# A change to a kernel

A Trainium2 kernel in Tile. Each change is traced through the code before it is run; then its result is given, and at the end why.

## The inputs

From the reference program:

~~~python
kernel_name = 'mk_adaln_d1_jaxref_r8_b2aa2c'
~~~

The reference program's inputs, by name, type and shape:

~~~text
L0_attn_x: float32 [32, 256, 128]
L0_attn_W_qkv: float32 [3072, 128]
L0_attn_b_qkv: float32 [3072]
L0_attn_W_o: float32 [128, 1024]
L0_attn_b_o: float32 [128]
L0_ffn_gate_weight: float32 [32, 128]
L0_ffn_gate_bias: float32 [32]
L0_ffn_w_gate: float32 [32, 128, 64]
L0_ffn_w_up: float32 [32, 128, 64]
L0_ffn_w_down: float32 [32, 64, 128]
L0_ffn_shared_w_gate: float32 [128, 64]
L0_ffn_shared_w_up: float32 [128, 64]
L0_ffn_shared_w_down: float32 [64, 128]
L0_ffn_anchor_w_gate: float32 [16, 128, 32]
L0_ffn_anchor_w_up: float32 [16, 128, 32]
L0_ffn_anchor_w_down: float32 [16, 32, 128]
L0_c: float32 [32, 128]
L0_wmod: float32 [128, 768]
~~~

## The kernel

This version passes the check below. Parts that the changes do not touch are left out, as marked.

~~~python
from contextlib import ExitStack
import concourse.bass as bass
import concourse.tile as tile
from concourse import mybir
from concourse._compat import with_exitstack
from concourse.masks import make_identity
F32 = mybir.dt.float32
U32 = mybir.dt.uint32
AF = mybir.ActivationFunctionType
ALU = mybir.AluOpType
AX = mybir.AxisListType
PSUM = bass.MemoryType.PSUM
DRAM = bass.MemoryType.DRAM
P = 128
B, S, D = 32, 256, 128
H, DH = 16, 64
E, EI = 32, 64
NG = 4
# ... lines 19 to 22 left out
CH = 512
NT = CH // P
BPC = CH // S
BLK = 32
NCH = B * S // CH
NP = H // 2
# ... lines 29 to 35 left out
LISTS = 2 * B * S // CH + NG - 1
# ... lines 37 to 41 left out
OWN = 16
ROW = D + (NG - 1) * GW + OWN
# ... lines 44 to 69 left out
):
# ... lines 71 to 74 left out
    const = ctx.enter_context(tc.tile_pool(name="const", bufs=1))
    wpool = ctx.enter_context(tc.tile_pool(name="weights", bufs=1))
    keep = ctx.enter_context(tc.tile_pool(name="keep", bufs=1))
# ... lines 78 to 82 left out
    rt = ctx.enter_context(tc.tile_pool(name="route", bufs=1))
    rowp = ctx.enter_context(tc.tile_pool(name="rows", bufs=3))
    until_experts = ctx.enter_context(ExitStack())
    early = until_experts.enter_context(tc.tile_pool(name="early", bufs=1))
# ... lines 87 to 95 left out
    bqk_sb = load("bqk_sb", [P, 2, NP], b_qk.rearrange("c p t -> p c t"), nc.scalar)
    wqkv_sb = early.tile([P, 3, H * DH], F32, tag="wqkv_sb", name="wqkv_sb")
# ... lines 98 to 106 left out
    bv_sb = load("bv_sb", [P, H * DH], b_v.partition_broadcast(P), nc.sync)
    load_qkv(0, 2, 2 * P, H * DH, nc.sync)
    load_qkv(2, 3, CH, H * DH, nc.sync)
    wo_sb = load("wo_sb", [P, NP, D], w_o.rearrange("(t p) m -> p t m", p=P), nc.sync)
    gw_sb = load("gw_sb", [P, E], gate_w, nc.sync, wpool)
# ... lines 112 to 138 left out
    for blk, rows, base in ((0, slice(0, P), 0), (2, slice(0, DH), -DH), (2, slice(DH, P), 0)):
# ... lines 140 to 149 left out
    before = const.tile([P, NG, NG], F32, tag="before", name="before")
# ... lines 151 to 155 left out
    behind = const.tile([P, P], F32, tag="behind", name="behind")
# ... lines 157 to 161 left out
    ones = const.tile([P, P], F32, tag="ones", name="ones")
    nc.gpsimd.memset(ones, 1.0)
    first = const.tile([P, 1], F32, tag="first", name="first")
# ... lines 165 to 191 left out
    BLANKS = (NG * SPAN + CH) // CH
    def write_blank(i):
        nc.sync.dma_start(
            out=rows_d[i * CH : (i + 1) * CH].rearrange("(p i) f -> p i f", i=NT), in_=blank
        )
    negbq = const.tile([P, NP], F32, tag="negbq", name="negbq")
# ... lines 198 to 206 left out
    score_banks = [[score_bank(f"psc_{b}_{h}") for h in range(2)] for b in range(BPC)]
# ... lines 208 to 210 left out
    with tc.tile_pool(name="mod", bufs=1) as mp, tc.tile_pool(
        name="mod_ps", bufs=1, space=PSUM
    ) as mps:
        TPB = NT // BPC
# ... lines 215 to 246 left out
        for b in range(BPC):
            part = slice(b * TPB, (b + 1) * TPB)
# ... lines 249 to 253 left out
            shift, scale = (pmb[:, b, j].unsqueeze(1).to_broadcast([P, TPB, D]) for j in (0, 1))
# ... lines 255 to 271 left out
        nc.vector.scalar_tensor_tensor(mod[:, 4:7:2, :], sgn, -1.0, g, ALU.add, ALU.mult)
# ... lines 273 to 275 left out
        nc.gpsimd.tensor_scalar(rr0, ss0, 1.0 / D, RMS_EPS, ALU.mult, ALU.add)
# ... lines 277 to 281 left out
        nc.vector.tensor_scalar_mul(negbq, bqk_sb[:, 0, :], -1.0)
    x1_all, h2_all = [], []
    for c in range(NCH):
        x1_all.append(keep.tile([P, NT, D], F32, tag=f"x1_{c}", name=f"x1_{c}"))
        h2_all.append(keep.tile([P, CH], F32, tag=f"h2_{c}", name=f"h2_{c}"))
    NS = NCH * NP
    LAG = 2
    HALF = NP // 2
    kept = const.tile([P, len(LEVELS), NG], F32, tag="kept", name="kept")
    with ExitStack() as actx:
        qk = until_experts.enter_context(tc.tile_pool(name="qk", bufs=3))
        vp = until_experts.enter_context(tc.tile_pool(name="v", bufs=2))
        st = until_experts.enter_context(tc.tile_pool(name="st", bufs=LAG + 2))
        vsp = until_experts.enter_context(tc.tile_pool(name="vs", bufs=2))
# ... lines 296 to 304 stand in the diff
        step_of = {}
        def by_batch(row):
            return row.unsqueeze(2).to_broadcast([P, BPC, TPB, D])
        def tokens(t):
            return t.rearrange("p (b i) d -> p b i d", b=BPC)
        def rsqrt(src, eps, name):
            e = small.tile([P, NT], F32, tag="rs_in", name=f"{name}_in")
# ... lines 312 to 325 left out
        def normalized(src, mv, name):
            r = rsqrt(mv[:, :, 1], LN_EPS, name)
            nm = small.tile([P, NT], F32, tag="nm", name=f"{name}_nm")
            nc.gpsimd.tensor_tensor(nm, mv[:, :, 0], r, ALU.mult)
# ... lines 330 to 337 left out
        def modulated(dst, h, mb):
            for out_, op, j in ((h, ALU.mult, 1), (dst, ALU.add, 0)):
                for b in range(BPC):
                    part = slice(b * TPB, (b + 1) * TPB)
# ... lines 342 to 381 left out
        def norm1_squares(c, half):
            if half == 0:
                chunk[c]["ss"] = small.tile([P, NT], F32, tag="ss", name=f"ss_{c}")
            for i in range(half * NT // 2, (half + 1) * NT // 2):
                sq = ln.tile([P, D], F32, tag="sq", name=f"sq_{c}_{i}")
# ... lines 387 to 389 left out
        def norm1_scale(c):
            h = chunk[c]["h"]
            ms = small.tile([P, NT], F32, tag="ms", name=f"ms_{c}")
            nc.gpsimd.tensor_scalar_mul(ms, chunk[c].pop("ss"), 1.0 / D)
# ... lines 394 to 396 left out
        def norm1_turn(c):
            n_t = nt_pool.tile([P, CH], F32, tag="n_t", name=f"n_t_{c}")
            nc.vector.transpose(n_t, chunk[c].pop("hb"))
            chunk[c]["n"] = n_t
        def norm1_send(c):
            chunk[c]["hb"] = through_dram(chunk[c].pop("h"), "xhln1", f"ln1_{c}")
        def in_halves(ps, a, b, start=True, stop=True, exchanged=False):
            for h in range(2):
                r = slice(h * DH, (h + 1) * DH)
                to = slice((1 - h) * DH, (2 - h) * DH) if exchanged else r
                nc.tensor.matmul(ps[to], a[:, r], b, start=start, stop=stop)
        def values(h2, i):
# ... lines 409 to 415 stand in the diff
            )
            return lambda: nc.vector.tensor_add(
                step_of["v", h2][:, i, :], pv, bv_sb[:, j * CH : (j + 1) * CH]
# ... lines 419 to 425 stand in the diff
            return lambda: nc.vector.tensor_scalar(
                q, pq, -1.0, negbq[:, t : t + 1], ALU.mult, ALU.add
# ... lines 428 to 434 stand in the diff
            return lambda: nc.scalar.activation(
                k, pk, AF.Identity, bias=bqk_sb[:, 1, t : t + 1]
            )
        def score_products(s):
            q, k = step_of.pop(("q", s)), step_of.pop(("k", s))
            ps = []
            for b in range(BPC):
                o = b * S
                pb = score_banks[b]
                for n in range(S // DH):
                    half = (0, 1, 1, 0)[n]
                    for h in range(2):
                        r = slice(h * DH, (h + 1) * DH)
                        nc.tensor.matmul(
                            pb[h][
                                half * DH : (half + 1) * DH,
                                n // 2 * P + n * DH : n // 2 * P + S,
                            ],
                            k[r, o + n * DH : o + (n + 1) * DH],
                            q[r, o + n * DH : o + S],
# ... lines 455 to 457 left out
                ps.append(pb)
            step_of["ps", s] = ps
            step_of["spare"] = ps[1][1][:, 3 * P :]
            step_of["e", s] = [[None, None] for _ in range(BPC)]
            step_of["mn", s] = st.tile([P, BPC, 2, 2], F32, tag="mn", name=f"mn_{s}")
            step_of["sm", s] = st.tile([P, BPC, 2, 2], F32, tag="sm", name=f"sm_{s}")
        def lowest(s, b, h):
            ps, mn = step_of["ps", s][b][h], step_of["mn", s]
            e = sp.tile([P, 3 * P], F32, tag="e", name=f"e_{s}_{b}_{h}")
            step_of["e", s][b][h] = e
            for kb in range(2):
                cols = slice(0, 2 * P) if kb == 0 else slice(2 * P, 3 * P)
                nc.vector.tensor_tensor_reduce(
                    e[:, cols], ps[:, cols], mask[:, cols], 1.0, 3e38,
                    ALU.add, ALU.min, mn[:, b, kb, h : h + 1],
                )
        def exponential(s, b, h):
            e, mn, sm = step_of["e", s][b][h], step_of["mn", s], step_of["sm", s]
            for kb in range(2):
                cols = slice(0, 2 * P) if kb == 0 else slice(2 * P, 3 * P)
                nc.scalar.activation(
                    e[:, cols], e[:, cols], AF.Exp, bias=mn[:, b, kb, h : h + 1], scale=-1.0,
                    accum_out=sm[:, b, kb, h : h + 1],
                )
        def inverse_sums(s):
            sm = step_of.pop(("sm", s))
# ... lines 484 to 487 left out
            step_of["rc", s] = rc
        def scaled_values(s):
            c, t = divmod(s, NP)
            vt, rc = step_of["v", s // HALF], step_of.pop(("rc", s))
            vs = vsp.tile([P, BPC * 2, 2, DH], F32, tag="vs", name=f"vs_{s}")
            col = (t % HALF) * P
            for b in range(BPC):
                nc.gpsimd.tensor_tensor(
                    vs[:, 2 * b : 2 * b + 2],
                    vt[:, 2 * b : 2 * b + 2, col : col + P].rearrange(
                        "p k (h d) -> p k h d", h=2
                    ),
                    rc[:, b].unsqueeze(3).to_broadcast([P, 2, 2, DH]),
                    ALU.mult,
                )
# ... lines 503 to 509 stand in the diff
                    for h in range(2):
                        e = es[b][h]
                        nc.tensor.matmul(
                            pav[h * DH : (h + 1) * DH, o + kb * P : o + S],
                            vs[:, 2 * b + kb, h, :],
                            e[:, 0 : 2 * P] if kb == 0 else e[:, 2 * P : 3 * P],
# ... lines 516 to 518 left out
            step_of["pav", s] = pav
        def heads_out(s):
            z = zp.tile([P, CH], F32, tag="z", name=f"z_{s}")
            nc.scalar.copy(z, step_of.pop(("pav", s)))
            step_of["z", s] = z
        def project(s):
            c, t = divmod(s, NP)
            if t == 0:
                chunk[c]["po"] = ps_wo.tile([P, NT, D], F32, tag="po", name=f"po_{c}")
            z = step_of.pop(("z", s))
            for i in range(NT):
                in_halves(
# ... lines 531 to 536 stand in the diff
        def rest_bias(c):
            x = tokens(chunk[c]["x"])
            for b in range(BPC):
                nc.gpsimd.tensor_tensor(
                    x[:, b], x[:, b], by_batch(chunk[c]["mg"][:, :, 1, :])[:, b], ALU.add
                )
        def rest_gate(c):
            o_t = ln.tile([P, NT, D], F32, tag="o_t", name=f"o_t_{c}")
            mg = chunk[c].pop("mg")
            for b in range(BPC):
                nc.vector.tensor_tensor(
                    tokens(o_t)[:, b], tokens(chunk[c]["po"])[:, b],
                    by_batch(mg[:, :, 0, :])[:, b], ALU.mult,
                )
            chunk[c]["o_t"] = o_t
        def rest_sum(c):
            nc.vector.tensor_add(x1_all[c], chunk[c].pop("x"), chunk[c].pop("o_t"))
        def norm2_moments(c):
            chunk[c]["st2"] = moments(x1_all[c], f"ln2_{c}")
        def norm2_aggregate(c):
            chunk[c]["mv2"] = aggregate(chunk[c].pop("st2"), f"ln2_{c}")
        def norm2_normalize(c):
            chunk[c]["xh"] = normalized(x1_all[c], chunk[c].pop("mv2"), f"ln2_{c}")
        def norm2_modulate(c):
            rows = rowp.tile([P, NT, ROW], F32, tag="rows", name=f"rows_{c}")
            nc.gpsimd.memset(rows[:, :, D + NG * GW :], 0.0)
            modulated(rows[:, :, 0:D], chunk[c].pop("xh"), chunk[c].pop("mb2"))
            chunk[c]["rows"] = rows
        def norm2_turn(c):
            nc.vector.transpose(h2_all[c], chunk[c].pop("hb2"))
        def norm2_send(c):
            chunk[c]["hb2"] = through_dram(chunk[c]["rows"][:, :, 0:D], "xhln2", f"ln2_{c}")
        def t_(shape, tag, c, dt=F32):
            return rt.tile([P, *shape], dt, tag=tag, name=f"{tag}_{c}")
        def spare(name):
            if "spare" in step_of:
                return step_of["spare"]
            return score_bank(name, (P, P))
        def route_logits(c):
            h2 = h2_all[c]
            pl = spare(f"pl_{c}").rearrange("p (i e) -> p i e", e=E)
            for i in range(NT):
                in_halves(pl[:, i, :], h2[:, i * P : (i + 1) * P], gw_sb)
# ... lines 580 to 585 stand in the diff
            chunk[c]["sig"] = sig
        def route_pairs(c):
            sc = t_([NT, E], "scb", c)
            nc.vector.tensor_add(sc, chunk[c]["sig"], gb_sb.unsqueeze(1).to_broadcast([P, NT, E]))
            scg = sc.rearrange("p t (g e) -> p (t g) e", g=NG)
            n = EPG // 2
            hi, lo = t_([NT * NG, n], "hi0", c), t_([NT * NG, n], "lo0", c)
# ... lines 593 to 595 left out
        def route_merge(c, n):
            hi, lo = chunk[c]["hi"], chunk[c]["lo"]
            hi2, lo2 = t_([NT * NG, n], f"hi{n}", c), t_([NT * NG, n], f"lo{n}", c)
            mid = t_([NT * NG, n], f"mid{n}", c)
# ... lines 600 to 604 left out
        def route_groups(c):
            hi, lo = chunk[c].pop("hi"), chunk[c].pop("lo")
            gs = t_([NT, NG], "gs", c)
# ... lines 608 to 622 left out
        def route_mask(c):
# ... lines 624 to 626 left out
            gm, gp = t_([NT, NG], "gm", c), t_([NT, NG], "gp", c)
            nc.vector.tensor_single_scalar(gm, rank, 2.0, ALU.is_lt)
            nc.vector.tensor_scalar(gp, rank, 2.0, -BIG, ALU.is_ge, ALU.mult)
            mk = t_([NT, E + 8], "mk", c)
            nc.gpsimd.memset(mk[:, :, E:], FILL)
            nc.vector.tensor_tensor(
                mk[:, :, 0:E].rearrange("p t (g e) -> p t g e", g=NG),
                scg.rearrange("p (t g) e -> p t g e", g=NG),
                gp.unsqueeze(3).to_broadcast([P, NT, NG, EPG]),
                ALU.add,
            )
            chunk[c].update(mk=mk, gm=gm, gp=gp)
        counts = {}
        def new_counts(c):
            counts[c] = rt.tile([P, NT + 1, NG], F32, tag="cnt", name=f"cnt_{c}", bufs=2)
            return counts[c]
        def route_counts(c):
            cnt, gm = counts[c], chunk[c]["gm"]
            for i in range(NT):
                nc.gpsimd.tensor_tensor(cnt[:, i + 1, :], cnt[:, i, :], gm[:, i, :], ALU.add)
        def route_ranks(c):
            cnt, gm = counts.pop(c), chunk[c]["gm"]
            pr = spare(f"pr_{c}")[:, 0 : (NT + 1) * NG].rearrange("p (i g) -> p i g", g=NG)
            in_halves(
                pr.rearrange("p i g -> p (i g)"), ones, cnt.rearrange("p i g -> p (i g)"),
                stop=False,
            )
            in_halves(
                pr[:, 0:NT, :].rearrange("p i g -> p (i g)"), behind,
                gm.rearrange("p i g -> p (i g)"), start=False,
# ... lines 657 to 662 stand in the diff
                nc.gpsimd.tensor_tensor(
                    kept[:, LEVELS.index(c), :], at[:, NT, :], origin, ALU.subtract
                )
            chunk[c]["at"] = at
        def route_place(c):
            gm, gp, at = (chunk[c].pop(k) for k in ("gm", "gp", "at"))
            hi = t_([NT, NG], "at_hi", c)
            ab = t_([2, NT], "ab", c)
            at = at[:, 0:NT, :]
            nc.vector.tensor_tensor(at, at, gm, ALU.mult)
            nc.vector.tensor_tensor(hi, at, gp, ALU.subtract)
            nc.vector.tensor_reduce(ab[:, 0, :], hi, AX.X, ALU.min)
            nc.vector.tensor_reduce(ab[:, 1, :], at, AX.X, ALU.max)
            ix = rt.tile([P, 2, NT], U32, tag="ix", name=f"ix_{c}", bufs=2)
            nc.vector.tensor_copy(ix, ab)
            nc.vector.tensor_tensor(
                at, at, ab[:, 0, :].unsqueeze(2).to_broadcast([P, NT, NG]), ALU.is_equal
            )
            to = t_([NT], "to", c)
            nc.gpsimd.tensor_scalar_add(to, row_of, float(c * CH))
            nc.vector.scalar_tensor_tensor(
                chunk[c]["rows"][:, :, D : D + NG * GW].rearrange("p i (g w) -> p i g w", w=GW)[:, :, :, GW - 1],
                at, -float(B * S), to.unsqueeze(2).to_broadcast([P, NT, NG]), ALU.mult, ALU.add,
# ... lines 686 to 697 left out
        def route_marks(c, n):
            mk, m = chunk[c]["mk"], chunk[c].pop(f"m{n}")
            w = t_([NT, E + 8], f"w{n}", c)
            for i in range(NT):
                nc.vector.match_replace(
                    out=w[:, i, :], in_to_replace=m[:, i, :], in_values=mk[:, i, :],
                    imm_value=MARK,
                )
            chunk[c][f"w{n}"] = w
        def route_weights(c):
# ... lines 708 to 717 left out
            one = t_([NT, E], "one", c)
# ... lines 719 to 721 left out
            chunk[c].update(w=w, ws=ws, one=one)
        def route_write(c):
            w, ws, one = (chunk[c].pop(k) for k in ("w", "ws", "one"))
            meta = chunk[c]["rows"][:, :, D : D + NG * GW].rearrange("p i (g w) -> p i g w", w=GW)
            nc.gpsimd.tensor_tensor(
                meta[:, :, :, 0:EPG], w.rearrange("p i (g e) -> p i g e", g=NG),
                ws.unsqueeze(2).unsqueeze(3).to_broadcast([P, NT, NG, EPG]), ALU.mult,
            )
            pair = one.rearrange("p t (g l e) -> p t g l e", g=NG, e=2)
            nc.gpsimd.tensor_tensor(
                meta[:, :, :, EPG : GW - 1], pair[:, :, :, :, 0], pair[:, :, :, :, 1], ALU.add
            )
        def route_send(c, n):
            rows, ix = chunk[c]["rows"], chunk[c]["ix"]
            i, k = divmod(n, 2)
            sent = nc.gpsimd.indirect_dma_start(
                out=rows_d[:, :],
                out_offset=bass.IndirectOffsetOnAxis(ap=ix[:, k, i : i + 1], axis=0),
                in_=rows[:, i, :],
                in_offset=None,
                bounds_check=NG * SPAN - 1,
                oob_is_err=False,
            )
            tc.declare_no_dep(sent.ins, group="rows", reason="each row is written once")
            tc.add_to_no_dep_group("rows", sent.ins)
            if c > EARLY:
                tc.declare_no_dep(
# ... lines 749 to 755 stand in the diff
            (-15, END, load_mod1),
            (-14, MID, norm1_moments),
            (-13, MID, norm1_aggregate),
            (-12, END, norm1_normalize),
            (-11, END, norm1_modulate),
            (-10, END, lambda c: norm1_squares(c, 0)),
            (-9, END, lambda c: norm1_squares(c, 1)),
            (-8, END, norm1_scale),
            (-7, END, norm1_send),
            (-4, TOP, norm1_turn),
            (7, END, load_mods),
            (9, END, rest_bias),
# ... lines 768 to 792 stand in the diff
                for n, at in enumerate((27, 27, 27, 27, 28, 29, 29, 30))
            ),
        ]
        def k_(shape, tag, dt=F32):
            return const.tile([P, *shape], dt, tag=tag, name=tag)
        def i_(tag, pattern, base=0):
            t = k_([n for _, n in pattern], tag)
# ... lines 800 to 809 left out
        def count_tiles(out_, counts_, at_least):
# ... lines 811 to 818 left out
            nc.vector.tensor_reduce(out_.rearrange("p l g -> p (l g)"), cmp, AX.X, ALU.add)
# ... lines 820 to 833 left out
        class Tiles:
# ... lines 835 to 839 left out
            def steps(self):
# ... lines 841 to 885 left out
                def g():
                    nc.vector.tensor_copy(self.table, self.where)
# ... lines 888 to 894 left out
        def count_taken():
            begin, _ = sums_before(full[:, 0, :], "tk")
            nc.vector.tensor_scalar(
                taken, begin, -1.0, float(FIRST), ALU.mult, ALU.add
# ... lines 899 to 901 left out
        def open_others():
            count_tiles(opened, kept, False)
            n = other_tiles.count.rearrange("p (l g) -> p l g", g=NG)
            r = other_tiles.row.rearrange("p (l g) -> p l g", g=NG)
            nc.vector.tensor_sub(n[:, 0:1], opened[:, 0:1], taken)
            nc.vector.tensor_sub(n[:, 1:], opened[:, 1:], opened[:, 0:-1])
            nc.vector.tensor_copy(r[:, 0:1], taken)
            nc.vector.tensor_copy(r[:, 1:], opened[:, 0:-1])
            nc.vector.scalar_tensor_tensor(
# ... lines 911 to 920 stand in the diff
                    at = soon.get(at + NP, at + NP) - NP
                portions.setdefault(c * NP + at, []).append((where, portion, c))
        def deal(s, where):
            for w, portion, c in portions.get(s, []):
                if w == where:
                    portion(c)
        for n, portion in enumerate([open_first, count_taken, *first_tiles.steps()]):
            portions.setdefault((EARLY + 4) * NP + n, []).append((END, lambda c, p=portion: p(), 0))
        nc.gpsimd.memset(new_counts(0), 0.0)
        nc.gpsimd.tensor_scalar_mul(counts[0][:, 0, :], origin, first)
        for at in range(min(portions), 0):
            for where in range(4):
                deal(at, where)
# ... lines 934 to 936 left out
            values(0, i)()
        query_product(1)()
        key_product(1)()
        blanks = list(range(BLANKS))
        for s in range(NS + LAG + 1):
            if s == NP + 1:
# ... lines 943 to 948 stand in the diff
                    lowest(s, 0, h)
                for h in range(2):
                    exponential(s, 0, h)
# ... lines 952 to 957 stand in the diff
            deal(s, PROD)
            if s < NS:
                lowest(s, 1, 0)
                exponential(s, 1, 0)
            if ahead:
                query_product(s + 2)()
            if s < NS:
                lowest(s, 1, 1)
                exponential(s, 1, 1)
            if ahead:
                key_product(s + 2)()
            deal(s, MID)
            if LAG < s <= NS + LAG:
                project(s - LAG - 1)
            if s // HALF + 1 < 2 * NCH:
                values(s // HALF + 1, s % HALF)()
            deal(s, END)
            for i in blanks[s * 3 : s * 3 + 3]:
                write_blank(i)
            step_of.pop("spare", None)
        until_experts.close()
        rwp = actx.enter_context(tc.tile_pool(name="rw", bufs=4, reuse_waits="tile"))
        wp = actx.enter_context(tc.tile_pool(name="gw", bufs=3, reuse_waits="tile"))
        mp = actx.enter_context(tc.tile_pool(name="meta", bufs=3, reuse_waits="tile"))
        bcp = actx.enter_context(tc.tile_pool(name="bc", bufs=3, reuse_waits="tile"))
        yp = actx.enter_context(tc.tile_pool(name="y", bufs=3, reuse_waits="tile"))
        share = actx.enter_context(tc.tile_pool(name="share", bufs=6, reuse_waits="tile"))
        fin = actx.enter_context(tc.tile_pool(name="fin", bufs=4, reuse_waits="tile"))
        hid = actx.enter_context(tc.tile_pool(name="hid", bufs=3, reuse_waits="tile"))
        cwd = actx.enter_context(tc.tile_pool(name="cwd", bufs=3, space=DRAM))
        y_d = dram.tile([2 * B * S, D], F32, tag="y_d", name="y_d")
        KU = EPG * EI // P
        PAIRS = NCH // 2 - 1
# ... lines 991 to 993 left out
            T[j]["of"] = (first_tiles, j) if j < FIRST else (other_tiles, j - FIRST)
        def fetch_rows(j):
            t = T[j]
            of, n = t["of"]
# ... lines 998 to 1001 left out
            rows = rows_d[bass.ds(r, CH), :]
# ... lines 1003 to 1011 left out
            if j < FIRST:
                for d in got:
# ... lines 1014 to 1016 left out
                    tc.add_to_no_dep_group("first tiles", d.ins)
        def fetch_weights(j):
            t = T[j]
            g = t.pop("g_sp")
# ... lines 1021 to 1027 left out
        def split_weights(j, key):
            t = T[j]
            raw = t[key]
            w = wp.tile([P, KU + 1, P], F32, tag=key, name=f"{key}_{j}", bufs=2)
# ... lines 1032 to 1036 left out
                w[:, KU, :].rearrange("p (i l) -> p i l", l=NG),
                raw[:, KU * P :].rearrange("p (l i) -> p i l", l=NG),
            )
            t[key] = [w[:, k, :] for k in range(KU + 1)]
        def weights_turn(j):
            t = T[j]
# ... lines 1043 to 1049 stand in the diff
            cd = cwd.tile([OWN, CH], F32, tag="cd", name=f"cd_{j}")
            nc.sync.dma_start(out=cd.rearrange("w (i p) -> i w p", p=P), in_=cwt)
            t["cd"] = cd
        def weights_spread(j):
            t = T[j]
            cd = t.pop("cd")
            bt = bcp.tile([P, 2, CH], F32, tag="bt", name=f"bt_{j}")
            for n, part in enumerate((cd[0:EPG], cd[EPG : GW - 1])):
                of = part.shape[0]
                nc.sync.dma_start(
                    out=bt[:, n, :], in_=part.unsqueeze(0).to_broadcast([P // of, of, CH])
                )
            t["bt"] = bt
        def rows_turn(j):
            t = T[j]
            t["h"] = mp.tile([P, CH], F32, tag="h", name=f"h_{j}", bufs=2)
            nc.vector.transpose(t["h"], t.pop("rh").rearrange("p x r -> p (x r)"))
        def up(j, k, part):
            t = T[j]
            cols = slice(part.start * P, part.stop * P)
            pg, pu = (
                score_bank(f"{n}_{j}_{k}") for n in ("pg", "pu")
            )
            for ps, key in ((pg, "wg"), (pu, "wu")):
                nc.tensor.matmul(
                    ps[:, cols], t[key][k], t["h"][:, cols], start=True, stop=True
                )
            a = hid.tile([P, CH], F32, tag="a", name=f"a_{j}_{k}_{part.start}")
# ... lines 1078 to 1081 left out
        def down(j, k, part, a):
            t = T[j]
            of, n = t["of"]
            if k == 0 and part.start == 0:
                t["g"] = nc.tensor.value_load(
                    of.table[0:1, 0, n : n + 1], min_val=0, max_val=NG - 1
# ... lines 1088 to 1094 stand in the diff
            w = (
                wd_sb.rearrange("p k d -> p (k d)")[:, bass.ds(t["g"] * (KU * D) + k * D, D)]
                if k < KU
                else ad_sb.rearrange("p k d -> p (k d)")[:, bass.ds(t["g"] * D, D)]
            )
            for i in range(NT)[part]:
                nc.tensor.matmul(
                    t["py"][:, i, :], a[:, i * P : (i + 1) * P], w,
                    start=k == 0 and i == part.start, stop=k == KU and i == part.stop - 1,
                )
        def send(j, part):
            t = T[j]
            y = yp.tile([P, NT, D], F32, tag="y", name=f"y_{j}_{part.start}")
            nc.scalar.copy(y[:, part], t["py"][:, part])
            ix = t["ix"]
            for i in range(NT)[part]:
                sent = nc.gpsimd.indirect_dma_start(
# ... lines 1112 to 1115 left out
                    bounds_check=2 * B * S - 1,
                    oob_is_err=False,
                )
                tc.declare_no_dep(sent.ins, group="y", reason="each row is written once")
                tc.declare_no_dep(sent.ins, group="read y", reason="those tokens are complete")
                tc.add_to_no_dep_group("y", sent.ins)
        def shared_up(n):
            cs = 2 * n, 2 * n + 1
            pg, pu = (score_bank(f"{k}_{n}") for k in ("sg", "su"))
            for ps, w in ((pg, sg_sb), (pu, su_sb)):
                for h, c in enumerate(cs):
                    nc.tensor.matmul(
                        ps[h * SI : (h + 1) * SI], w, h2_all[c], start=True, stop=True
                    )
            a = hid.tile([P, CH], F32, tag="a", name=f"sa_{n}")
            nc.scalar.activation(a, pg, AF.Silu)
            nc.vector.tensor_mul(a, a, pu)
            return n, a
        def shared_down(n, a, banks):
            cs = 2 * n, 2 * n + 1
            py = [
                p.tile([P, NT, D], F32, tag=tag, name=f"sy_{c}")
                for c, (p, tag) in zip(cs, banks)
            ]
            for i in range(NT):
                for h in range(2):
                    nc.tensor.matmul(
                        py[h][:, i, :],
                        a[h * SI : (h + 1) * SI, i * P : (i + 1) * P],
                        sd_sb[h * SI : (h + 1) * SI],
                        start=True,
                        stop=True,
                    )
            for h, c in enumerate(cs):
                if n < PAIRS:
                    (nc.scalar.copy, nc.vector.tensor_copy)[h](
                        h2_all[c], py[h].rearrange("p i d -> p (i d)")
                    )
                    continue
                o = h2_all[c].rearrange("p (i d) -> p i d", d=D)
                for b in range(BPC):
                    nc.vector.tensor_tensor(
                        tokens(o)[:, b], tokens(py[h])[:, b], by_batch(S_[c]["gate"])[:, b],
                        ALU.mult,
                    )
                nc.vector.tensor_add(x1_all[c], x1_all[c], o)
# ... lines 1162 to 1180 left out
        def pass_sum(c):
            s0, s1 = S_[c]["s"]
            nc.vector.tensor_add(s0, s0, s1)
            if c < 2 * PAIRS:
                nc.vector.tensor_add(s0, s0, h2_all[c].rearrange("p (i d) -> p i d", d=D))
            for b in range(BPC):
                (nc.gpsimd if c < started_late else nc.vector).tensor_tensor(
                    tokens(s0)[:, b], tokens(s0)[:, b], by_batch(S_[c]["gate"])[:, b], ALU.mult
                )
        def pass_rest(c, b):
            s0, s1 = (tokens(s)[:, b] for s in S_[c]["s"])
            part = slice(b * TPB, (b + 1) * TPB)
            nc.vector.tensor_add(s0, s0, s1)
            nc.vector.tensor_tensor(s0, s0, by_batch(S_[c]["gate"])[:, b], ALU.mult)
            nc.vector.tensor_add(s0, s0, x1_all[c][:, part])
            nc.sync.dma_start(out=out_v[c][:, part], in_=s0)
        def pass_out(c):
            s0 = S_[c]["s"][0]
            nc.vector.tensor_add(s0, s0, x1_all[c])
            nc.sync.dma_start(out=out_v[c], in_=s0)
        for j in range(3):
            fetch_rows(j)
# ... lines 1203 to 1209 stand in the diff
            if prev is not None:
                shared_down(*prev, two_banks)
            prev = now
            for where in range(4):
                deal(step, where)
            step += 1
# ... lines 1216 to 1226 left out
        shared_down(*prev, two_banks)
# ... lines 1228 to 1235 left out
        for j in range(LISTS):
            bounds = (0, NT) if j < LISTS - 1 else (0, NT // 2, NT - 1, NT)
            parts = [slice(*p) for p in zip(bounds, bounds[1:])]
            for k, part in ((k, part) for part in parts for k in range(KU + 1)):
# ... lines 1240 to 1259 left out
                if step <= last:
                    half = (j * (KU + 1) + k) % 2
                    for where in ((TOP, PROD), (MID, END))[half]:
                        deal(step, where)
                    step += half
                elif late:
                    late.pop(0)()
                if (j, k) in due:
                    due.pop((j, k))()
                if k == 4 and started < NCH and complete[started] <= j:
                    if started == NCH - 2:
                        load_gate(NCH - 1)
                    pass_load(started)
                    at = ((j + 2, 0), (j + 2, 4)) if j < LISTS - 2 else ((j + 1, 2), (j + 1, 4))
                    due[at[0]] = lambda c=started: pass_sum(c)
                    due[at[1]] = lambda c=started: pass_out(c)
# ... lines 1276 to 1282 stand in the diff
            due[at]()
        for c in range(started, NCH):
            for b in range(BPC):
                pass_rest(c, b)
def kernel(**inputs):
    import numpy as _np
    import concourse.bacc as _bacc
    import concourse.tile as _tile
    from concourse import mybir as _mybir
    from concourse.bass_utils import run_bass_kernel_spmd as _run
    def get(name):
        return _np.asarray(inputs["L0_" + name])
    b_qkv = get("attn_b_qkv").reshape(H * DH, 3).T
    host = {
        "x": get("attn_x").reshape(B * S, D),
        "w_qkv": get("attn_W_qkv").reshape(H * DH, 3, D).transpose(1, 2, 0),
        "b_qk": b_qkv[0:2].reshape(2, NP, P).transpose(0, 2, 1),
# ... lines 1300 to 1304 left out
        "w_gate": get("ffn_w_gate").transpose(1, 0, 2).reshape(D, E * EI),
        "w_up": get("ffn_w_up").transpose(1, 0, 2).reshape(D, E * EI),
        "w_down": get("ffn_w_down").reshape(E * EI, D),
# ... lines 1308 to 1326 left out
    args.append(nc.dram_tensor("out_0_dram", (B * S, D), F32, kind="ExternalOutput").ap())
# ... lines 1328 to 1331 left out
~~~

## The check

Each version is built for the chip and then run in the instruction-level simulator with its race detector on. The run must end, and the outputs must be finite and agree with the reference within bounds. A version can fail by a data race, a semaphore race, a deadlock, NaN or inf, wrong values, a read of memory that it has not written, or a refusal by the build. The simulator fills memory that was never written with NaN and refuses most reads of bytes that still belong to an earlier tile. Tile gives a tile its slot at its first write; tiles of one tag take their slots in the order in which the code first writes them, while other ready work may be reordered; a deadlock over slots is found when the kernel is built.

## Change 1, to the kernel above

~~~diff
--- before.py
+++ after.py
@@ -296,9 +296,14 @@
         zp = until_experts.enter_context(tc.tile_pool(name="z", bufs=2))
         hdp = actx.enter_context(tc.tile_pool(name="hd", bufs=2, space=DRAM))
         sp = until_experts.enter_context(tc.tile_pool(name="s", bufs=4 * (LAG + 1)))
-        ps_mm = actx.enter_context(tc.tile_pool(name="ps_mm", bufs=2, space=PSUM))
-        ps_av = actx.enter_context(tc.tile_pool(name="ps_av", bufs=1, space=PSUM))
+        ps_mm = actx.enter_context(tc.tile_pool(name="ps_mm", bufs=1, space=PSUM))
         ps_wo = actx.enter_context(tc.tile_pool(name="ps_wo", bufs=1, space=PSUM))
+        turns_mm = [0]
+        bank_of = {}
+        def mm_bank(name):
+            turns_mm[0] += 1
+            bank_of[name] = f"mm{turns_mm[0] % 3}"
+            return ps_mm.tile([P, CH], F32, tag=bank_of[name], name=name)
         chunk = [{} for _ in range(NCH)]
         chunk[0].update(x=x0, n=n_0)
         chunk[1].update(x=x1_in)
@@ -409,7 +414,7 @@
             c, j = divmod(h2, 2)
             if i == 0:
                 step_of["v", h2] = vp.tile([P, NT, CH], F32, tag="vt", name=f"v_{c}_{j}")
-            pv = ps_mm.tile([P, CH], F32, tag="mm", name=f"pv_{c}_{j}_{i}")
+            pv = mm_bank(f"pv_{c}_{j}_{i}")
             in_halves(
                 pv, chunk[c]["n"][:, i * P : (i + 1) * P], wqkv_sb[:, 2, j * CH : (j + 1) * CH],
                 exchanged=i % 2 == 1,
@@ -419,7 +424,7 @@
             )
         def query_product(s):
             c, t = divmod(s, NP)
-            pq = ps_mm.tile([P, CH], F32, tag="mm", name=f"pq_{s}")
+            pq = mm_bank(f"pq_{s}")
             in_halves(pq, wqkv_sb[:, 0, t * P : (t + 1) * P], chunk[c]["n"])
             q = qk.tile([P, CH], F32, tag="q", name=f"q_{s}")
             step_of["q", s] = q
@@ -428,7 +433,7 @@
             )
         def key_product(s):
             c, t = divmod(s, NP)
-            pk = ps_mm.tile([P, CH], F32, tag="mm", name=f"pk_{s}")
+            pk = mm_bank(f"pk_{s}")
             in_halves(pk, wqkv_sb[:, 1, t * P : (t + 1) * P], chunk[c]["n"])
             k = qk.tile([P, CH], F32, tag="k", name=f"k_{s}")
             step_of["k", s] = k
@@ -503,7 +508,7 @@
             step_of["vs", s] = vs
         def weighted_sums(s):
             vs, es = step_of.pop(("vs", s)), step_of.pop(("e", s))
-            pav = ps_av.tile([P, CH], F32, tag="av", name=f"pav_{s}")
+            pav = mm_bank(f"pav_{s}")
             for b in range(BPC):
                 o = b * S
                 for kb in range(2):
@@ -531,6 +536,108 @@
                     chunk[c]["po"][:, i, :], z[:, i * P : (i + 1) * P], wo_sb[:, t, :],
                     start=t == 0 and i == 0, stop=t == NP - 1 and i == NT - 1,
                 )
+        def part_of(n):
+            return slice(n * DH, (n + 1) * DH)
+        def wait_for(made, first):
+            tc.add_manual_dep(
+                made.ins, first.ins.name,
+                mybir.DependencyInfo(mybir.DependencyClass.Sync, mybir.DependencyReason.DATA),
+                reason="both halves of the rows add to one bank",
+            )
+        def done(made):
+            seen = nc.sync.nop()
+            wait_for(seen, made)
+            return seen
+        def quarters(ps, r, a, b, start, stop, exchanged=False, behind=None):
+            for h in range(2):
+                made = nc.tensor.matmul(
+                    ps[part_of(1 - h if exchanged else h)], a[part_of(r), part_of(h)],
+                    b[part_of(r)], start=start, stop=stop,
+                )
+                if h == 0 and behind is not None:
+                    wait_for(made, behind)
+            return made
+        def sums_of_quarter(s, pav, b, n, start, stop, behind=None):
+            r = (0, 1, 1, 0)[n]
+            at = n // 2 * P + n * DH
+            for h in range(2):
+                made = nc.tensor.matmul(
+                    pav[part_of(h), b * S + n * DH : (b + 1) * S],
+                    step_of["vs", s][part_of(r), 2 * b + n // 2, h, :],
+                    step_of["e", s][b][h][part_of(r), at : n // 2 * P + S],
+                    start=start, stop=stop,
+                )
+                if h == 0 and behind is not None:
+                    wait_for(made, behind)
+            return made
+        def step_in_quarters(s):
+            w, o = s - LAG, s - LAG - 1
+            c, t = divmod(s + 2, NP)
+            co, to = divmod(o, NP)
+            h2, i = s // HALF + 1, s % HALF
+            cv, j = divmod(h2, 2)
+            n = chunk[c]["n"]
+            nv = chunk[cv]["n"][:, i * P : (i + 1) * P]
+            if i == 0:
+                step_of["v", h2] = vp.tile([P, NT, CH], F32, tag="vt", name=f"v_{cv}_{j}")
+            z = step_of.pop(("z", o))
+            qw, kw = (wqkv_sb[:, k, t * P : (t + 1) * P] for k in range(2))
+            vw = wqkv_sb[:, 2, j * CH : (j + 1) * CH]
+            def output_part(r, k, behind=None):
+                return quarters(
+                    chunk[co]["po"][:, k, :], r, z[:, k * P : (k + 1) * P], wo_sb[:, to, :],
+                    start=to == 0 and r == 1 and k == 0,
+                    stop=to == NP - 1 and r == 0 and k == NT - 1, behind=behind,
+                )
+            if to == 0:
+                chunk[co]["po"] = ps_wo.tile([P, NT, D], F32, tag="po", name=f"po_{co}")
+            pav = mm_bank(f"pav_{s}")
+            sums_of_quarter(w, pav, 0, 0, True, False)
+            rest_of_values()
+            sums_of_quarter(w, pav, 0, 3, False, False)
+            sums_of_quarter(w, pav, 1, 0, False, False)
+            output_part(1, 0, behind=later.pop("po", None))
+            sums = done(sums_of_quarter(w, pav, 1, 3, False, False))
+            pq = mm_bank(f"pq_{s}")
+            queries = quarters(pq, 0, qw, n, True, False)
+            for x in range(1, NT):
+                made = output_part(1, x)
+            step_of["pav", w] = pav
+            sums_of_quarter(w, pav, 0, 1, False, False, behind=sums)
+            pk = mm_bank(f"pk_{s}")
+            before_ = done(queries), done(made)
+            keys = done(quarters(pk, 0, kw, n, True, False))
+            sums_of_quarter(w, pav, 0, 2, False, False)
+            sums_of_quarter(w, pav, 1, 1, False, False)
+            sums_of_quarter(w, pav, 1, 2, False, True)
+            step_of.pop(("vs", w)), step_of.pop(("e", w))
+            heads_out(w)
+            quarters(pq, 1, qw, n, False, True, behind=before_[0])
+            for x in range(NT):
+                made = output_part(0, x, behind=None if x else before_[1])
+            later["po"] = done(made)
+            q, k = (qk.tile([P, CH], F32, tag=x, name=f"{x}_{s + 2}") for x in "qk")
+            step_of["q", s + 2], step_of["k", s + 2] = q, k
+            later["q"] = lambda: nc.vector.tensor_scalar(
+                q, pq, -1.0, negbq[:, t : t + 1], ALU.mult, ALU.add
+            )
+            quarters(pk, 1, kw, n, False, True, behind=keys)
+            later["k"] = lambda: nc.scalar.activation(
+                k, pk, AF.Identity, bias=bqk_sb[:, 1, t : t + 1]
+            )
+            pv = mm_bank(f"pv_{s}")
+            values_ = done(quarters(pv, 0, nv, vw, True, False, exchanged=i % 2 == 1))
+            def rest():
+                quarters(pv, 1, nv, vw, False, True, exchanged=i % 2 == 1, behind=values_)
+                later["v"] = lambda: nc.vector.tensor_add(
+                    step_of["v", h2][:, i, :], pv, bv_sb[:, j * CH : (j + 1) * CH]
+                )
+            later["pv"] = rest
+        later = {}
+        def rest_of_values():
+            later.pop("pv", lambda: None)()
+        def evict(name):
+            later.pop(name, lambda: None)()
         def load_mods(c):
             chunk[c]["mg"] = batch_rows(c, 4, "mg")
             chunk[c]["mb2"] = batch_rows(c, 2, "mb2")
@@ -580,6 +687,26 @@
             th = t_([NT, E], "th", c)
             nc.scalar.activation(th, pl, AF.Tanh, scale=0.5)
             chunk[c]["th"] = th
+        def spares(columns):
+            return [score_banks[1][r][:, 3 * P : 3 * P + columns] for r in range(2)]
+        def logits_in_quarters(c):
+            h2 = h2_all[c]
+            pl = spares(NT * E)
+            for i in range(NT):
+                for r in range(2):
+                    quarters(
+                        pl[r][:, i * E : (i + 1) * E], r, h2[:, i * P : (i + 1) * P], gw_sb,
+                        True, True,
+                    )
+            chunk[c]["pl"] = pl
+        def both(out_, ps):
+            nc.vector.tensor_copy(out_, ps[0])
+            nc.vector.tensor_add(out_, out_, ps[1])
+        def logits_tanh(c):
+            x, th = t_([NT, E], "lg", c), t_([NT, E], "th", c)
+            both(x.rearrange("p i e -> p (i e)"), chunk[c].pop("pl"))
+            nc.scalar.activation(th, x, AF.Tanh, scale=0.5)
+            chunk[c]["th"] = th
         def route_sigmoid(c):
             sig = t_([NT, E], "sig", c)
             nc.vector.tensor_scalar(sig, chunk[c].pop("th"), 0.5, 0.5, ALU.mult, ALU.add)
@@ -657,6 +784,22 @@
             )
             at = t_([NT + 1, NG], "at", c)
             nc.scalar.copy(at, pr)
+            ranks_kept(c, at)
+        def ranks_in_quarters(c):
+            cnt, gm = counts[c], chunk[c]["gm"]
+            pr = spares((NT + 1) * NG)
+            for r in range(2):
+                quarters(pr[r], r, ones, cnt.rearrange("p i g -> p (i g)"), True, False)
+                quarters(
+                    pr[r][:, 0 : NT * NG], r, behind, gm.rearrange("p i g -> p (i g)"), False, True
+                )
+            chunk[c]["pr"] = pr
+        def ranks_sum(c):
+            counts.pop(c)
+            at = t_([NT + 1, NG], "at", c)
+            both(at.rearrange("p i g -> p (i g)"), chunk[c].pop("pr"))
+            ranks_kept(c, at)
+        def ranks_kept(c, at):
             if c + 1 < NCH:
                 nc.gpsimd.tensor_scalar_mul(new_counts(c + 1)[:, 0, :], at[:, NT, :], first)
             if c in LEVELS:
@@ -749,7 +892,7 @@
                     sent.ins, group="first tiles", reason="they hold rows of earlier chunks"
                 )
                 tc.add_to_no_dep_group("late rows", sent.ins)
-        TOP, PROD, MID, END = range(4)
+        TOP, PROD, MID, END, LAST = range(5)
         NORM1 = 11
         table = [
             (-15, END, load_x),
@@ -768,25 +911,25 @@
             (11, TOP, rest_gate),
             (12, MID, rest_sum),
             (13, MID, norm2_moments),
-            (14, TOP, norm2_aggregate),
+            (14, PROD, norm2_aggregate),
             (14, END, norm2_normalize),
             (15, END, norm2_modulate),
             (16, END, norm2_send),
-            (19, TOP, norm2_turn),
+            (19, PROD, norm2_turn),
             (19, PROD, route_logits),
             (20, MID, route_sigmoid),
-            (21, TOP, route_pairs),
+            (21, PROD, route_pairs),
             (21, MID, lambda c: route_merge(c, 2)),
             (22, MID, lambda c: route_merge(c, 1)),
             (22, END, route_groups),
-            (23, TOP, route_mask),
+            (23, PROD, route_mask),
             (23, END, route_counts),
             (23, MID, route_top),
-            (24, TOP, lambda c: route_marks(c, 6)),
+            (24, PROD, lambda c: route_marks(c, 6)),
             (24, PROD, route_ranks),
             (24, MID, lambda c: route_marks(c, 1)),
-            (25, TOP, route_weights),
-            (26, TOP, route_place),
+            (25, PROD, route_weights),
+            (26, PROD, route_place),
             (26, END, route_write),
             *(
                 (at, END, lambda c, n=n: route_send(c, n))
@@ -911,10 +1054,21 @@
                 r, r, float(CH), origin.unsqueeze(1).to_broadcast([P, len(LEVELS), NG]),
                 ALU.mult, ALU.add,
             )
+        QUARTERS = range(LAG + 1, NS - HALF)
+        in_quarters = {
+            route_logits: ((19, LAST, logits_in_quarters), (20, TOP, logits_tanh)),
+            route_ranks: ((24, LAST, ranks_in_quarters), (25, TOP, ranks_sum)),
+        }
+        def portions_of(c):
+            for at, where, portion in table[0 if c else NORM1 :]:
+                if portion in in_quarters and c * NP + at in QUARTERS:
+                    yield from in_quarters[portion]
+                else:
+                    yield at, where, portion
         portions = {}
         soon = {-6: 0, -5: 0, -4: 0, -3: 0, -2: 1, -1: 1, 0: 2, 1: 2}
         for c in range(NCH):
-            for at, where, portion in table[0 if c else NORM1 :]:
+            for at, where, portion in portions_of(c):
                 if c == 1 and portion is load_x:
                     continue
                 if c == 1:
@@ -943,6 +1097,7 @@
                 late_loads()
             ahead = s + 2 < NS
             deal(s, TOP)
+            evict("k")
             if s < NS:
                 score_products(s)
                 for h in range(2):
@@ -952,6 +1107,24 @@
             if 1 <= s <= NS:
                 inverse_sums(s - 1)
                 scaled_values(s - 1)
+            if s in QUARTERS:
+                step_in_quarters(s)
+                evict("v")
+                deal(s, PROD)
+                for h in range(2):
+                    lowest(s, 1, h)
+                    exponential(s, 1, h)
+                evict("q")
+                if s + 1 not in QUARTERS:
+                    rest_of_values()
+                    evict("v")
+                deal(s, MID)
+                deal(s, END)
+                deal(s, LAST)
+                for i in blanks[s * 3 : s * 3 + 3]:
+                    write_blank(i)
+                step_of.pop("spare", None)
+                continue
             if LAG <= s < NS + LAG:
                 weighted_sums(s - LAG)
                 heads_out(s - LAG)
@@ -1043,7 +1216,7 @@
             rw = t.pop("rw")
             t["ix"] = mp.tile([P, NT], U32, tag="ix", name=f"iy_{j}", bufs=5)
             nc.vector.tensor_copy(t["ix"], rw[:, :, GW - 1])
-            pc = ps_mm.tile([NT * OWN, P], F32, tag="mm", name=f"pc_{j}")
+            pc = ps_mm.tile([NT * OWN, P], F32, tag="mm1", name=f"pc_{j}")
             nc.tensor.transpose(pc, rw.rearrange("p i w -> p (i w)"), ident)
             cwt = mp.tile([NT * OWN, P], F32, tag="cwt", name=f"cwt_{j}", bufs=2)
             nc.scalar.copy(cwt, pc)
@@ -1088,7 +1261,7 @@
                 )
             if k == 0:
                 t["py"] = (
-                    ps_av.tile([P, NT, D], F32, tag="av", name=f"py_{j}_{part.start}")
+                    ps_mm.tile([P, NT, D], F32, tag="mm0", name=f"py_{j}_{part.start}")
                     if (j + (part.start == NT // 2)) % 2
                     else ps_wo.tile([P, NT, D], F32, tag="po", name=f"py_{j}_{part.start}")
                 )
@@ -1203,7 +1376,7 @@
         for j in range(2):
             fetch_weights(j)
         step = NS + LAG + 1
-        two_banks = tuple(zip((ps_av, ps_wo), ("av", "po")))
+        two_banks = tuple(zip((ps_mm, ps_wo), ("mm0", "po")))
         prev = None
         for n in range(PAIRS):
             now = shared_up(n)
@@ -1276,7 +1449,7 @@
                     started += 1
         down(*prev)
         send(LISTS - 1, prev[2])
-        shared_down(*shared_up(PAIRS), ((ps_mm, "mm"), (ps_mm, "mm")))
+        shared_down(*shared_up(PAIRS), ((ps_mm, "mm1"), (ps_mm, "mm2")))
         for c in range(started, NCH):
             pass_load(c, nc.scalar)
         for at in sorted(due):
~~~

### Trace

1. The diff in order.
- `ps_mm` (2 banks) and `ps_av` (1) become `ps_mm` with bufs=1 and tags mm0, mm1, mm2, dealt by `mm_bank`.
- `pv`, `pq`, `pk`, `pav` take `mm_bank`.
- New helpers: `wait_for`, `done`, `quarters`, `sums_of_quarter`, `step_in_quarters`, `later`.
- New `spares`, `logits_in_quarters`, `logits_tanh`, `ranks_in_quarters`, `ranks_sum`, on columns 384.. of `score_banks[1][0]` and `[1][1]`. New rt tag `lg`.
- New slot LAST; several TOP portions move to PROD.
- `QUARTERS = range(3, 124)` (NS=128, HALF=4), `portions_of`, and the branch in the main loop.
- `pc` takes mm1, `py` and `two_banks` take mm0, the last `shared_down` takes mm1 and mm2.

2. PSUM total. Before: 2+1+1 banks plus four score banks, which is 8. After: mm0, mm1, mm2, po and the four, again 8. Every [P,512] fp32 tile is 2 KiB. Whether an omitted line still uses `ps_av` or tag "mm" cannot be seen.

3. Bank rotation. Each step makes pav, pq, pk, pv, so with 3 tags step s has pav=a, pq=a+1, pk=a+2, pv=a. Step s+1 has pav=a+1, pq=a+2, pk=a, pv=a+1. In step s, pv follows `heads_out(w)`, which reads pav. pav(s+1) follows pq(s), read by `evict("q")` in step s. pq(s+1) follows pk(s), read by `evict("k")` at the top of s+1.

4. Does pk(s+1) stall for ever on pv(s)? The reader of pv(s) is `later["v"]`, emitted by `evict("v")` after `step_in_quarters(s+1)`, so after pk's first write in the code. pk cannot have the slot until that `tensor_add` is done. The add needs the `rest` matmuls (before pk), `bv_sb`, and a vt slot. For i=0, h2=m, vt needs vt(m-2) free; its last reader is `scaled_values(4m-5)`, called in step 4m-4 before the quarter step. None of these needs pk(s+1), and the add is ready vector work that may be placed ahead. Tag order pv(s), pk(s+1) is kept. No cycle follows.

5. Row tiles in one bank. The Trainium skill's PSUM page says two TensorE writes from different row tiles of one tiling mode into one bank and quadrant collide, so here each change of r within a bank needs a completion wait.
- pav: n=0 and n=3 are r=0, ending with `sums = done(...)`; n=1 has `behind=sums`, and n=2 follows with r=1.
- pq: `before_[0]` before r=1. pk: `keys`. pv: `values_`.
- po: r=1 for k=0..3, then `before_[1]` before r=0; `later["po"]` before the next step's r=1.

The wait is on h=0 alone. The h=1 matmul is behind it in the same bank's queue order, and the TensorE page says matmuls start and complete in program order. `done` takes the last h=1 matmul, so one wait covers both halves.

6. Direction of the edge: `tc.add_manual_dep(made.ins, first.ins.name, ...)` puts the later instruction first, the dependence second. The nop on Sync waits for PE's completion, then PE waits for the nop. Here the nop itself waits on the matmul's semaphore, so its increment is sound.

7. Accumulation flags. pav: b=0,n=0 has start=True on h=0 (partitions 0-63) and h=1 (64-127), columns 0:256. n=3 adds at 192:256. b=1,n=0 finds clear bits at 256:512 and overwrites. n=1 adds at 64.., n=2 at 128... po: start only at `to == 0 and r == 1 and k == 0`, the first one issued. Other k columns overwrite, then r=0 adds. These are right.

8. Operand geometry. Scores put key block n at half (0,1,1,0)[n], columns n//2*128+n*64 up to n//2*128+256: (0,256), (64,256), (256,384), (320,384). `sums_of_quarter` uses the same r and `at`. Odd value tiles are exchanged, which matches block 2 on partitions 64-127. The skipped columns are the masked ones, whose exponentials contribute nothing.

9. First trip s=3: w=1, o=0; `z` 0 comes from `heads_out(0)` in step 2; vs 1 from step 2; h2=1, i=3, and vt 1 was made at step 0. q_5 is written in step 3, k_5 at step 4's top, both read at step 5. Middle, s=12: h2=4, i=0, cv=2, and n of chunk 2 is turned at 16-4=12 TOP. In the same step `rest` for s=11 reads n of chunk 1. Queries of chunk 1 up to step 13 already need two live n tiles, so that old tile is live anyway. Last, s=123: `s + 1 not in QUARTERS` runs `rest_of_values` and evicts v; k_125 leaves at step 124's top.

10. Step 124 returns to `project` with K=128 into the same po bank, after r=0 quarters, with no new wait. A K=128 matmul occupies row groups 0-1 too, the ones the last r=0 matmul uses, and r=1 was completed before that r=0 work began. The skill measures the collision only for row tiles of one tiling mode, so this access remains a residual risk.

11. Slots of z, vs, e. z has 2: z(s-3) and z(s-2) overlap in the step, which fits. vs has 2 (s-1, s-2). e has 12 for three steps of four. These fit.

12. Spares. Score bank [1][r] gets only row tile h=r from `score_products`, and `logits_in_quarters` writes bank r with row half r, so row tiles never mix. Reads come at the next TOP, before the next scores. `both` copies one PSUM source, then adds one PSUM with one SBUF input: legal. Ranks: the `ones` group starts 20 columns, `behind` adds to 16; the sum of r=0 and r=1 gives the whole contraction. In `ranks_in_quarters`, `behind` is the const tile passed as `a`.

13. Schedule moves. Logits LAST 19, tanh TOP 20, sigmoid MID 20. Ranks LAST 24, sum TOP 25, place PROD 26. `new_counts(c+1)` at 8c+25 precedes `route_counts` at 8c+31. LAST is dealt only in the quarter branch, and `portions_of` places it only there: c=13 logits at 123, tanh at 124 TOP. c=13 ranks at 128 stays on the old path.

14. Names pq_3 and pq_4 appear twice (`query_product(4)` and step 4). `up` already passes one name to `score_bank` for several parts of the last list, which suggests repeats are tolerated; `lg` adds only 512 bytes per partition.

15. Expert phase: py alternates mm0 and po, pc is alone on mm1 and copied at once, and the final pair takes mm1 and mm2. Each is released by its reader.

16. No certain fault was found. The riskiest new access is the alternation of row halves in one bank, closed by `if h == 0 and behind is not None: wait_for(made, behind)`. What remains is the change of tiling at step 124 and the builder's handling of the late reader of pv. The forecast is a pass, with a PSUM race as the main alternative.

Verdict before the run: it passes the check (chance of passing: 73 in 100).

### Result

The version passed the check.

## Why change 1 passed

A near version failed with a data race:

~~~text
PsumBankConflict: PSUM bank conflict (core 0): PE WRITE(pav_3_660) and the earlier PE WRITE(pav_3_660) both use PSUM bank 6, partitions 0-31, and nothing orders them: the earlier instruction is PE instruction #123 and engine PE is only synchronized with PE instructions through #96. PSUM collision: two Tensor Engine matmuls from different row tiles (stationary operands at SBUF partitions 0 and 64, tiling mode 64x64) write the same PSUM bank quadrant (partitions 0-63 and 0-63) without ordering. The PE array runs different row tiles of one tiling mode concurrently; on trn2 this is NRT error 1004 (PSUM_COLLISION) at 4 or more fp32 columns per matmul and silently wrong sums at 1-2 columns.
[cut]
~~~

From that version to this one (the hunks that bear on the fault; 12 others are left out):

~~~diff
--- before.py
+++ after.py
@@ -533,5 +539,15 @@
         def part_of(n):
             return slice(n * DH, (n + 1) * DH)
-        def quarters(ps, r, a, b, start, stop, exchanged=False, after=None):
+        def wait_for(made, first):
+            tc.add_manual_dep(
+                made.ins, first.ins.name,
+                mybir.DependencyInfo(mybir.DependencyClass.Sync, mybir.DependencyReason.DATA),
+                reason="both halves of the rows add to one bank",
+            )
+        def done(made):
+            seen = nc.sync.nop()
+            wait_for(seen, made)
+            return seen
+        def quarters(ps, r, a, b, start, stop, exchanged=False, behind=None):
             for h in range(2):
                 made = nc.tensor.matmul(
@@ -539,27 +555,19 @@
                     b[part_of(r)], start=start, stop=stop,
                 )
-                if h == 0 and after is not None:
-                    wait_(made, after)
+                if h == 0 and behind is not None:
+                    wait_for(made, behind)
             return made
-        def marked(made):
-            return made
-        def wait_(made, first):
-            tc.add_manual_dep(
-                made.ins, first.ins.name,
-                mybir.DependencyInfo(mybir.DependencyClass.Sync, mybir.DependencyReason.DATA),
-                reason="both halves of the rows add to one bank",
-            )
-        def sums_of_quarter(s, b, n, start, stop, after=None):
+        def sums_of_quarter(s, pav, b, n, start, stop, behind=None):
             r = (0, 1, 1, 0)[n]
             at = n // 2 * P + n * DH
             for h in range(2):
                 made = nc.tensor.matmul(
-                    step_of["pav", s][part_of(h), b * S + n * DH : (b + 1) * S],
+                    pav[part_of(h), b * S + n * DH : (b + 1) * S],
                     step_of["vs", s][part_of(r), 2 * b + n // 2, h, :],
                     step_of["e", s][b][h][part_of(r), at : n // 2 * P + S],
                     start=start, stop=stop,
                 )
-                if h == 0 and after is not None:
-                    wait_(made, after)
+                if h == 0 and behind is not None:
+                    wait_for(made, behind)
             return made
         def step_in_quarters(s):
@@ -573,58 +581,53 @@
             if i == 0:
                 step_of["v", h2] = vp.tile([P, NT, CH], F32, tag="vt", name=f"v_{cv}_{j}")
-            if to == 0:
-                chunk[co]["po"] = ps_wo.tile([P, NT, D], F32, tag="po", name=f"po_{co}")
             z = step_of.pop(("z", o))
-            pav, pk, pq, pv = (
-                ps_mm.tile([P, CH], F32, tag="mm", name=f"{k}_{s}") for k in ("pav", "pk", "pq", "pv")
-            )
-            step_of["pav", w] = pav
             qw, kw = (wqkv_sb[:, k, t * P : (t + 1) * P] for k in range(2))
             vw = wqkv_sb[:, 2, j * CH : (j + 1) * CH]
-            def project_part(r, k, after=None):
+            def output_part(r, k, behind=None):
                 return quarters(
                     chunk[co]["po"][:, k, :], r, z[:, k * P : (k + 1) * P], wo_sb[:, to, :],
                     start=to == 0 and r == 1 and k == 0,
-                    stop=to == NP - 1 and r == 0 and k == NT - 1, after=after,
-                )
-            sums_of_quarter(w, 0, 0, True, False)
+                    stop=to == NP - 1 and r == 0 and k == NT - 1, behind=behind,
+                )
+            if to == 0:
+                chunk[co]["po"] = ps_wo.tile([P, NT, D], F32, tag="po", name=f"po_{co}")
+            pav = mm_bank(f"pav_{s}")
+            sums_of_quarter(w, pav, 0, 0, True, False)
             rest_of_values()
-            sums_of_quarter(w, 0, 3, False, False)
-            sums_of_quarter(w, 1, 0, False, False)
-            project_part(1, 0, after=later.pop("po", None))
-            first_sums = marked(sums_of_quarter(w, 1, 3, False, False))
-            second = marked(project_part(1, 1))
-            half = slice(0, CH // 2)
-            quarters(pk[:, half], 0, kw, n[:, half], True, False)
-            sums_of_quarter(w, 0, 1, False, False, after=second)
-            project_part(0, 0, after=second)
-            sums_of_quarter(w, 0, 2, False, False)
-            project_part(0, 1)
-            sums_of_quarter(w, 1, 1, False, False)
-            third = marked(project_part(0, 2))
-            half = slice(CH // 2, CH)
-            keys = marked(quarters(pk[:, half], 0, kw, n[:, half], False, False))
-            sums_of_quarter(w, 1, 2, False, True)
+            sums_of_quarter(w, pav, 0, 3, False, False)
+            sums_of_quarter(w, pav, 1, 0, False, False)
+            output_part(1, 0, behind=later.pop("po", None))
+            sums = done(sums_of_quarter(w, pav, 1, 3, False, False))
+            pq = mm_bank(f"pq_{s}")
+            queries = quarters(pq, 0, qw, n, True, False)
+            for x in range(1, NT):
+                made = output_part(1, x)
+            step_of["pav", w] = pav
+            sums_of_quarter(w, pav, 0, 1, False, False, behind=sums)
+            pk = mm_bank(f"pk_{s}")
+            before_ = done(queries), done(made)
+            keys = done(quarters(pk, 0, kw, n, True, False))
+            sums_of_quarter(w, pav, 0, 2, False, False)
+            sums_of_quarter(w, pav, 1, 1, False, False)
+            sums_of_quarter(w, pav, 1, 2, False, True)
             step_of.pop(("vs", w)), step_of.pop(("e", w))
             heads_out(w)
-            project_part(1, 2, after=third)
-            last_part = marked(project_part(1, 3))
-            queries = marked(quarters(pq, 0, qw, n, True, False))
-            quarters(pk, 1, kw, n, False, True, after=keys)
+            quarters(pq, 1, qw, n, False, True, behind=before_[0])
+            for x in range(NT):
+                made = output_part(0, x, behind=None if x else before_[1])
+            later["po"] = done(made)
             q, k = (qk.tile([P, CH], F32, tag=x, name=f"{x}_{s + 2}") for x in "qk")
             step_of["q", s + 2], step_of["k", s + 2] = q, k
+            later["q"] = lambda: nc.vector.tensor_scalar(
+                q, pq, -1.0, negbq[:, t : t + 1], ALU.mult, ALU.add
+            )
+            quarters(pk, 1, kw, n, False, True, behind=keys)
             later["k"] = lambda: nc.scalar.activation(
                 k, pk, AF.Identity, bias=bqk_sb[:, 1, t : t + 1]
             )
-            later["po"] = marked(project_part(0, 3, after=last_part))
-            first_values = marked(quarters(pv, 0, nv, vw, True, False, exchanged=i % 2 == 1))
-            quarters(pq, 1, qw, n, False, True, after=queries)
-            later["q"] = lambda: nc.vector.tensor_scalar(
-                q, pq, -1.0, negbq[:, t : t + 1], ALU.mult, ALU.add
-            )
+            pv = mm_bank(f"pv_{s}")
+            values_ = done(quarters(pv, 0, nv, vw, True, False, exchanged=i % 2 == 1))
             def rest():
-                quarters(
-                    pv, 1, nv, vw, False, True, exchanged=i % 2 == 1, after=first_values
-                )
+                quarters(pv, 1, nv, vw, False, True, exchanged=i % 2 == 1, behind=values_)
                 later["v"] = lambda: nc.vector.tensor_add(
                     step_of["v", h2][:, i, :], pv, bv_sb[:, j * CH : (j + 1) * CH]
~~~

The weakest place is pav, which row halves 0 and 64 add to within one step. In both versions the matmuls for n=0 and n=3 come first, then n=1 and n=2, and both versions ask for a Sync edge before n=1.

The near version passed a TensorE matmul straight to `wait_`, because `marked` only did `return made`. Its message reports two unordered writes to pav_3_660, stationary partitions 0 and 64, with PE synchronized with itself only through #96 while the earlier write is #123. The direct edge therefore gave no effective wait in time; why the builder did not supply one is not printed. The colliding pair is likely an n=0 or n=3 matmul with an n=1 or n=2 matmul.

Here `sums = done(sums_of_quarter(w, pav, 1, 3, False, False))` creates `seen = nc.sync.nop()`, which waits for the matmul, and n=1 has `behind=sums`. The edge now crosses engines twice. The same `done` guards pq, pk, pv and po.

The deciding rule comes from the message and the skill's PSUM page: different row tiles of one tiling mode may not write one bank and quadrant unordered. The tag rotation and the operand reordering changed too, and no run isolates the nop.

The trace in hindsight. The forecast was right. Step 5 decided it, listing the guard for each bank, and step 6 followed the Sync nop to PE completion. Neither asked whether a direct TensorE to TensorE edge would have served, which is what the near run shows failing.



Steps 3, 4, 7, 9 and 13 recount correctly. The pass settles, for the checker, the doubts about unseen uses of `ps_av` or "mm" (step 2), the late reader of pv (step 4), repeated names (step 14) and the tiling change at step 124 (step 10). On the chip, step 10 is not run. Step 8's remark on masked columns rested on left-out mask lines, and step 14's tolerance of repeated names on the repeated names in `up`.

To carry over. When a change splits a contraction into row tiles that add to one PSUM bank, check that each switch of row half waits on completion of the other half, and follow the edge through its intermediate engine: an edge requested directly between two TensorE instructions did not order them in the near run.
